# A change to a kernel

A Trainium2 kernel in raw Bass. Each change is traced through the code before it is run; then its result is given, and at the end why.

## The inputs

From the reference program:

~~~python
kernel_name = 'mk_decoder_preln_d2_seqx_r8_e7a213'
~~~

The reference program's inputs, by name, type and shape:

~~~text
x: float32 [2, 512, 128]
ctx_1024: float32 [2, 77, 128]
mask_BxSxS2_bk1: bool [2, 512, 77]
mask_Bx1x1xS2_if1: int32 [2, 1, 1, 77]
L0_attn_W_in: float32 [384, 128]
L0_attn_W_out: float32 [128, 128]
L0_attn_W_g1: float32 [128, 128]
L0_attn_W_g2: float32 [128, 128]
L0_attn_ln_w: float32 [128]
L0_xattn_Wq: float32 [128, 128]
L0_xattn_bq: float32 [128]
L0_xattn_Wk: float32 [128, 128]
L0_xattn_bk: float32 [128]
L0_xattn_Wv: float32 [128, 128]
L0_xattn_bv: float32 [128]
L0_xattn_Wo: float32 [128, 128]
L0_xattn_bo: float32 [128]
L0_ffn_Wr: float32 [128, 8]
L0_ffn_br: float32 [8]
L0_ffn_W1: float32 [8, 128, 256]
L0_ffn_W3: float32 [8, 128, 256]
L0_ffn_W2: float32 [8, 256, 128]
L1_attn_Wq: float32 [128, 128]
L1_attn_bq: float32 [128]
L1_attn_Wk: float32 [128, 128]
L1_attn_bk: float32 [128]
L1_attn_Wv: float32 [128, 128]
L1_attn_bv: float32 [128]
L1_xattn_Wq: float32 [128, 128]
L1_xattn_bq: float32 [128]
L1_xattn_Wk: float32 [128, 128]
L1_xattn_bk: float32 [128]
L1_xattn_Wv: float32 [128, 128]
L1_xattn_bv: float32 [128]
L1_xattn_Wo: float32 [128, 128]
L1_xattn_bo: float32 [128]
L1_ffn_Wr: float32 [128, 8]
L1_ffn_W1: float32 [8, 128, 512]
L1_ffn_b1: float32 [8, 512]
L1_ffn_W2: float32 [8, 512, 128]
L1_ffn_b2: float32 [8, 128]
~~~

## The kernel

This version passes the check below. Parts that the changes do not touch are left out, as marked.

~~~python
from collections import namedtuple
from contextlib import ExitStack
import numpy as np
import concourse.bass as bass
from concourse import mybir
ALU = mybir.AluOpType
ACT = mybir.ActivationFunctionType
AX = mybir.AxisListType
F32 = mybir.dt.float32
F32R = mybir.dt.float32r
BF16 = mybir.dt.bfloat16
U32 = mybir.dt.uint32
I32 = mybir.dt.int32
U8 = mybir.dt.uint8
B, S, D = 2, 512, 128
P = 128
TPB = S // P
NT = B * TPB
KEYS, H, HD = 77, 16, 8
HK = H * KEYS
GH = 4
NG = H // GH
GF = GH * HD
GK = GH * KEYS
NJ = 3
REST = GK - 2 * P
JROWS = [P, P, 2 * REST]
JCOL = ((0, GK + REST), (P, GK + REST + P), (2 * P, 2 * P))
NM = 2 * NJ
NBLK = 2 * NG + NG // 2
MKEYS = ((0, 25), (25, 51), (51, KEYS))
MC = len(MKEYS)
MN = 26
NPAIR = NT // 2
HV = H - GH
def parted(l, i):
    return l == 0 or i >= 3
def partings(g):
    return sum(parted(n // NT, n % NT) for n in range(g))
E0, I0 = 8, 256
C0 = I0 // P
E1, I1 = 8, 512
C1 = I1 // P
CAP = int(S / E1 * 1.25)
SLOTS = E1 * CAP
NY = SLOTS // P
YT_AT = [-(-P * (k + 1) // CAP) + 1 for k in range(NY)]
MIX = P + 2 * E1
DPT_ORDER = [(0, 0), (0, 1), (1, 0), (0, 2), (1, 1), (1, 2), (0, 3), (1, 3), (0, 4), (1, 4)]
DPT_EARLY = 2
LEVELS = 8
EPS = 1e-5
BIG = 1024.0
XSCALE = float(HD) ** -0.5
ASCALE = float(D) ** -0.5
LN_X, LN_X0, LN_X0E, LN_F0, LN_ATT, LN_X1, LN_F1, LN_F1E = range(8)
LN_AT = {kb: n for n, kb in enumerate([
    (LN_X, 0), (LN_X, 1), (LN_X0, 0), (LN_X0E, 0), (LN_X0, 1), (LN_X0E, 1), (LN_F0, 0), (LN_F0, 1),
    (LN_ATT, 0), (LN_X1, 0), (LN_ATT, 1), (LN_X1, 1), (LN_F1, 0), (LN_F1, 1), (LN_F1E, 1)])}
def rows(k, b):
    if k in (LN_X0, LN_X0E) or (b and k in (LN_F1, LN_F1E)):
        return b * TPB + (2 if k in (LN_X0E, LN_F1E) else 0), 2
    return b * TPB, TPB
def norm_before(k, b):
    k = {LN_F1E: LN_F1, LN_X0E: LN_X0}.get(k, k)
    return max([n + 1 for (_, bb), n in LN_AT.items() if bb == b and n < LN_AT[k, b]], default=0)
def x0_unit(u):
    return LN_X0E if u % 2 else LN_X0, u // 2
def queries(l, b):
    return NPAIR * l + b
O_BANK = (1, 3, 5, 6)
OUT_BANK = (0, 2, 5, 6)
def block_at(j, k):
    return NG * j + k if j < 2 else 2 * NG + k // 2
def mask_at(j, k):
    return 2 * j + k % 2
def pair_bank(p):
    return 3 if p == NPAIR - 1 else 6
UNITS = [(b, e) for b in range(B) for e in range(E0)]
def down_bank(i):
    return 6 if i == len(UNITS) - 1 else 4
LEVEL_BANK = ((5, 6), (7, 4))
LG_BANK, Q_BANK = (1, 7), (0, 2)
VREP_AT = (((3, 0), (1, 0), (2, 0)), ((6, 0), (6, 2 * P), (7, 0)))
A_TILES = ((0,), (1, 3), (2,))
A_COLS = (S, S, 2 * P)
A_PLACE = {0: (0, 0), 1: (1, 0), 3: (1, 3 * P), 2: (2, 0)}
A_BANK = ((5, 6, 5, 6, 5, 6, 5), (5, 6, 7, 5, 6, 4, 6))
def columns(*parts):
    at, out = 0, {}
    for name, n in parts:
        out[name] = (at, n)
        at += n
    return out, at
EARLY, EARLY_N = columns(("ident", P), ("win", 3 * D), ("wg1", D), ("wg2", D), ("wout", D), ("lnw", 1))
FIRST_N = P + 3 * D
GLA_MASK_N = P + (LEVELS - 1) * P // 2
WORK, WORK_N = columns(
# ... lines 99 to 106 left out
HALF, HALF_N = columns(("ident", P), ("below", P), ("ones", P), ("future", P), ("maskout", GH * MN))
FILL_START = 14
FILL_LEVELS = (2, 3)
FILL_GLA = (5, 4)
FILL_ROUTING = (6, 4, 3)
FILL_OTHER = 6
def program(nc, x, early, glamask, work, half, padmask, keymask, keyrows, ffn0, ffn1, out):
    ctx = ExitStack()
    with ctx:
        def sb(name, shape, dt=F32):
            return ctx.enter_context(nc.sbuf_tensor(name, shape, dt))
        X = sb("X", [P, NT, D])
        N = sb("N", [P, NT, D])
# ... lines 120 to 135 left out
        grstd = sb("grstd", [P, NT])
        def wk(name, lo=0, n=None):
            at, size = WORK[name]
            return work_sb[:, at + lo:at + (size if n is None else lo + n)]
        def ea(name, lo=0, n=None):
            at, size = EARLY[name]
            return early_sb[:, at + lo:at + (size if n is None else lo + n)]
        def hf(name, rows=P):
            at, size = HALF[name]
            return half_sb[0:rows, at:at + size].bitcast(BF16)
        def arena(name, cols):
            offset = -(-nc.sbuf_base // 32) * 32
            return sb(name, [P, cols]), offset
# ... lines 149 to 154 left out
        yT = region_a[:, ndp:ndp + nyt].rearrange("p (b n) -> p b n", b=B)
        yhi = nc.alloc_sbuf_tensor_at("yhi", [P, B, NY, D], F32R, offset=offset_a + 4 * (ndp + nyt))
        ylo = nc.alloc_sbuf_tensor_at("ylo", [P, B, NY, D], F32R, offset=offset_a + 4 * (ndp + 2 * nyt))
# ... lines 158 to 161 left out
        ffn1_sb = region_e[:, :].rearrange("p (e m i) -> p e m i", e=E1, m=2)
# ... lines 163 to 182 left out
        qT = sb("qT", [P, B, S])
# ... lines 184 to 197 left out
        wslot = sb("wslot", [P, B, NY])
# ... lines 199 to 215 left out
        h1 = region_d[:, nx:nx + nh].rearrange("p (i c n) -> p i c n", i=2, c=C1)
        vrep_sb = region_d[:, 0:B * NJ * 2 * D].rearrange("p (b j n) -> p b j n", b=B, j=NJ)
        banks = ctx.enter_context(nc.psum_tensor("banks", [P, 8, 512], F32))
        bank = [banks[:, i, :] for i in range(8)]
# ... lines 220 to 232 left out
        s = namedtuple("Signals", names)(*[ctx.enter_context(nc.semaphore(n)) for n in names])
# ... lines 234 to 237 left out
        ident = ea("ident")
        def total(level, b):
            if level == 0:
                return seq(decay, b)
            at = sum(NT * P >> i for i in range(1, level))
            n = S >> level
            return totals[:, at + b * n:at + (b + 1) * n]
        def totalled(level, b):
            return b * (LEVELS - 1) + level
        def rows_made(b, j, half_):
            return b * TPB * (1 + half_) + j + 1
        @block.sync
        def _(sp):
            sp.dma_start(X[:, 0:TPB, :], x[0].rearrange("(j p) d -> p j d", p=P)).then_inc(s.x_in0, 16)
            sp.dma_start(early_sb[:, 0:FIRST_N], early[:, 0:FIRST_N]).then_inc(s.early_in, 16)
            sp.dma_start(X[:, TPB:NT, :], x[1].rearrange("(j p) d -> p j d", p=P)).then_inc(s.x_in1, 16)
            sp.dma_start(early_sb[:, FIRST_N:], early[:, FIRST_N:]).then_inc(s.rest_in, 16)
            sp.dma_start(glam[:, 0:GLA_MASK_N], glamask).then_inc(s.glam_in, 16)
            sp.dma_start(work_sb[:, :], work).then_inc(s.work_in, 16)
            sp.wait_ge(s.work_in, 16)
            sp.dma_start(ffn0_sb[:, :, :, :], ffn0.rearrange("p (e m i) -> p e m i", e=E0, m=3)).then_inc(s.ffn0_in, 16)
            sp.wait_ge(s.gu, C0 * len(UNITS))
            sp.dma_start(ffn1_sb[:, :, :, :], ffn1.rearrange("p (e m i) -> p e m i", e=E1, m=2)).then_inc(s.ffn1_in, 16)
            for b in range(B):
                sp.wait_ge(s.final, b + 1)
                sp.dma_start(out[b].rearrange("(j p) d -> p j d", p=P),
                             X[:, b * TPB:(b + 1) * TPB, :]).then_inc(s.out_done, 16)
            sp.wait_ge(s.out_done, 16 * B)
        @block.gpsimd
        def _(pool):
            pool.memset(A, 0.0).then_inc(s.A_zero, 1)
            pool.wait_ge(s.early_in, 16)
            pool.wait_ge(s.rest_in, 16)
            pool.dma_start(half_sb[:, :], half).then_inc(s.half_in, 16)
            pool.dma_start(keymask_sb[:, :], keymask).then_inc(s.masks_in, 16)
            pool.dma_start(keyrows_sb[:, :, :], keyrows).then_inc(s.masks_in, 16)
            pool.wait_ge(s.x_in1, 16)
            pool.dma_start(padmask_sb[:, :], padmask).then_inc(s.masks_in, 16)
            pool.memset(minus[:, :], -1.0 / P).then_inc(s.minus, 1)
            for b in range(B):
                pool.wait_ge(s.f_ready, b + 1)
                for lv in range(1, LEVELS):
                    if lv > 1:
                        pool.wait_ge(s.tot_step, totalled(lv - 1, b))
                    t = total(lv - 1, b).rearrange("p (n two) -> p n two", two=2)
                    pool.tensor_tensor(total(lv, b), t[:, :, 0], t[:, :, 1], ALU.mult).then_inc(s.tot_step, 1)
            for lv in range(1, LEVELS):
                for b in range(B):
# ... lines 286 to 293 left out
                    right = t[:, :, 1].rearrange("p (n one) -> p n one", one=1).broadcast_to([P, S // (2 * seg), seg])
                    pool.tensor_tensor(kv, kv, right, ALU.mult).then_inc(s.ks_step, 1)
            pool.wait_ge(s.work_in, 16)
            pool.wait_ge(s.kT_ready, 1)
            def key_blocks(l, b):
                pool.tensor_tensor(
                    kblk[:, l, b, :].rearrange("p (h k) -> p h k", h=GH),
                    kT[:, l, b * KEYS:(b + 1) * KEYS].rearrange("p (one k) -> p one k", one=1).broadcast_to([P, GH, KEYS]),
                    wk("headmask").rearrange("p (h one) -> p h one", one=1).broadcast_to([P, GH, KEYS]), ALU.mult).then_inc(s.kblk_ready, 1)
            def values(l, b):
                pool.wait_ge(s.vr_kept, NJ * (b + 1))
                m = wk("summask") if l == 0 else rowm1[:, b, :, :].rearrange("p m f -> p (m f)")
                pool.tensor_tensor(
                    vblk[:, l, b, :, :].rearrange("p j (g f) -> p j g f", g=NG // 2),
                    vrep_sb[:, b, :, l * D:(l + 1) * D].rearrange("p j (g f) -> p j g f", g=NG // 2),
                    m.rearrange("p (j one f) -> p j one f", j=NJ, one=1).broadcast_to([P, NJ, NG // 2, 2 * GF]), ALU.mult).then_inc(s.vb_ready, 1)
            for l in range(2):
                for b in range(B):
                    key_blocks(l, b)
            values(0, 0)
            def add_bias(l, b):
                pool.wait_ge(s.bo_ready, 1)
                pool.wait_ge(s.normed, TPB * (LN_AT[LN_X1 if l else LN_X0E, b] + 1))
                xs = X[:, b * TPB:(b + 1) * TPB, :]
                bo = wk("bo1" if l else "bo0").rearrange("p (one d) -> p one d", one=1).broadcast_to([P, TPB, D])
                pool.tensor_tensor(xs, xs, bo, ALU.add).then_inc(s.x_bias, 1)
            def attention(b):
                pool.wait_ge(s.a_max, b + 1)
                pool.partition_all_reduce(gmax[:, b:b + 1], amax[:, b, 3:4], P, bass.bass_isa.ReduceOp.max).then_inc(s.a_gmax, 1)
                pool.wait_ge(s.a_sum, b + 1)
                pool.partition_all_reduce(gsum[:, b:b + 1], asum[:, b, 3:4], P, bass.bass_isa.ReduceOp.add).then_inc(s.a_gsum, 1)
            pool.dma_start(whi[:, :, :], ffn0.rearrange("p (e m i) -> p e (m i)", e=E0, m=3)[:, :, 0:2 * I0]).then_inc(s.w_hi, 16)
            add_bias(0, 0)
# ... lines 327 to 342 left out
            add_bias(1, 1)
            pool.tensor_copy(mix[:, :, 0:P], ident.rearrange("p (one c) -> p one c", one=1).broadcast_to([P, NT, P])).then_inc(s.mix, 1)
            for n, (b, t, m) in enumerate(((0, 0, TPB), (1, 0, 2), (1, 2, 2))):
                pool.wait_ge(s.n_hi, n + 1)
# ... lines 347 to 349 left out
        def _(act):
            def ln_rstd(k, b):
                i = LN_AT[k, b]
                moments, logvar, rstd = moments2[:, i % 2], logvar2[:, i % 2], rstd2[:, i % 2]
                act.wait_ge(s.moments, i + 1)
                if i >= 2:
                    act.wait_ge(s.normed, TPB * (i - 1))
                n = rows(k, b)[1]
                act.activation(logvar[:, 0:n], moments[:, 0:n, 1], ACT.Ln, bias=tiny[:, 0:1]).then_inc(s.logvar, 1)
                act.wait_ge(s.logvar, i + 1)
                act.activation(rstd[:, 0:n], logvar[:, 0:n], ACT.Exp, scale=-0.5).then_inc(s.rstd, 1)
            def ln_out(k, b):
                act.wait_ge(s.turned, LN_AT[k, b] + 1)
                if k == LN_F0:
                    act.copy(xhi[:, b, :], bank[7][:, :]).then_inc(s.x_hi, 1)
                t, n = rows(k, b)
                act.copy(nT[:, t * P:(t + n) * P], bank[7][:, 0:n * P]).then_inc(s.nT, 1)
# ... lines 367 to 388 left out
            def value_rows(b, js):
                for j in js:
                    k, at = VREP_AT[b][j]
                    act.wait_ge(s.vrep, NJ * b + max(i for i in range(NJ) if VREP_AT[b][i][0] == k) + 1)
                    act.copy(vrep_sb[:, b, j, :], bank[k][:, at:at + 2 * D]).then_inc(s.vr_kept, 1)
# ... lines 394 to 403 left out
            def gla_rstd(u):
                act.wait_ge(s.g_moments, u + 1)
                act.activation(glogvar[:, 2 * u:2 * u + 2], gmoments[:, 2 * u:2 * u + 2, 1], ACT.Ln, bias=tiny[:, 0:1]).then_inc(s.g_logvar, 1)
                act.wait_ge(s.g_logvar, u + 1)
                act.activation(grstd[:, 2 * u:2 * u + 2], glogvar[:, 2 * u:2 * u + 2], ACT.Exp, scale=-0.5).then_inc(s.g_rstd, 1)
            def gla_turned(u):
                act.wait_ge(s.og_T, u + 1)
                act.copy(pair(g1T, u), bank[4][:, 0:2 * P]).then_inc(s.ogT_ready, 1)
            def query0(u):
                act.wait_ge(s.q_mm, u + 1)
                if u == 0:
                    act.wait_ge(s.bq_scaled, 1)
                act.activation(qT[:, u // 2, (u % 2) * 2 * P:(u % 2 + 1) * 2 * P], bank[7 if u else 0][:, 0:2 * P], ACT.Identity,
                               bias=bqs[:, 0:1], scale=XSCALE).then_inc(s.xq_ready, 1)
            def norm_hi(k, b):
                act.wait_ge(s.normed, TPB * (LN_AT[k, b] + 1))
                t, n = rows(k, b)
                act.copy(xhi[:, b, (t % TPB) * P:(t % TPB + n) * P], N[:, t:t + n, :].rearrange("p j d -> p (j d)")).then_inc(s.n_hi, 1)
            def query1(b):
                act.wait_ge(s.q_mm, queries(1, b) + 1)
                act.wait_ge(s.score, TPB * (b + 1))
                act.activation(qT[:, b, :], bank[7 if b else 5][:, :], ACT.Identity, bias=bqs[:, 1:2], scale=XSCALE).then_inc(s.xq_ready, 1)
            def turned_probs(l, i, j):
                g = l * NT + i
                buf, t, r = g // 2 % 2, g % 2, JROWS[j]
                if t == 0 and j == 0 and g // 2 >= 2:
                    act.wait_ge(s.pv, g // 2 - 1)
                act.wait_ge(s.pT, NJ * g + j + 1)
                at, n = block_at(j, 0), NG if j < 2 else NG // 2
                act.copy(ptT[buf][0:r, at:at + n, t, :],
                         bank[4 + (NJ * g + j) % 2][0:r, 0:n * P].rearrange("p (c q) -> p c q", c=n)).then_inc(s.pT_ready, 1)
            def inverse(n):
                act.wait_ge(s.pv, n + 1)
                act.activation(logsum[:, :], bank[pair_bank(n % NPAIR)][:, 2 * P:4 * P], ACT.Ln).then_inc(s.log_r, 1)
                act.wait_ge(s.log_r, n + 1)
                if n:
                    act.wait_ge(s.heads_r, n)
                act.activation(rsum[:, :], logsum[:, :], ACT.Exp, scale=-1.0).then_inc(s.rsum_r, 1)
# ... lines 442 to 459 left out
            def router_exp(b):
                cf = coef[:, b * TPB:(b + 1) * TPB, :]
                act.wait_ge(s.b_shift, b + 1)
                act.activation(cf, cf, ACT.Exp).then_inc(s.b_exp, 1)
            def probs_exp(l, i):
                g = l * NT + i
                act.wait_ge(s.probs_ready, g + 1)
                n = (HV if parted(l, i) else H) * KEYS
                act.activation(probs[:, g % 2, 0:n], probs[:, g % 2, 0:n], ACT.Exp).then_inc(s.exp_ready, 1)
            def last_heads(l, i):
                g = l * NT + i
                act.wait_ge(s.rmax, g + 1)
                if g >= 2:
                    act.wait_ge(s.pT, NJ * (g - 1))
                for h in range(GH):
                    last = act.activation(probs[:, g % 2, (HV + h) * KEYS:(HV + h + 1) * KEYS], bank[NG - 1][:, h * KEYS:(h + 1) * KEYS],
                                          ACT.Exp, bias=rowmax[:, g % 2, HV + h:HV + h + 1])
                last.then_inc(s.high, 1)
# ... lines 478 to 595 left out
            def dispatched(b, halves):
                for hf_ in halves:
                    act.wait_ge(s.xd, 2 * b + hf_ + 1)
                    act.copy(xd[:, 4 * hf_:4 * hf_ + 4, b, :],
                             bank[6 * b + hf_][:, 0:4 * CAP].rearrange("p (e c) -> p e c", e=4)).then_inc(s.xd_ready, 1)
            ln_rstd(LN_F1, 1)
            ln_rstd(LN_F1E, 1)
# ... lines 603 to 607 left out
            def turned_slots(n):
                b, k = DPT_ORDER[n]
                act.wait_ge(s.dpT, n + 1)
                act.copy(dpT[:, b, k, :, :].rearrange("p (m j) c -> p m (j c)", m=2), banks[:, 0:2, 0:2 * MIX]).then_inc(s.dpT_ready, 1)
            dispatched(0, (0, 1))
            turned_slots(0)
            dispatched(1, (0,))
            turned_slots(1)
            for it in range(E1):
                for c in (2, 3):
                    act.wait_ge(s.h_mm, 2 * it + 2)
                    if it >= 2 and c == 2:
                        act.wait_ge(s.y_mm, it - 1)
                    last = act.activation(h1[:, it % 2, c, :], bank[3][:, (c % 2) * B * CAP:(c % 2 + 1) * B * CAP], ACT.Relu,
                                          bias=wk("b1", it * C1 + c, 1))
                last.then_inc(s.h_act, 1)
                if it == 0:
                    dispatched(1, (1,))
                turned_slots(it + DPT_EARLY)
            for b in range(B):
                act.wait_ge(s.comb, b + 1)
                act.copy(qT[:, b, :], bank[6 + b][:, :]).then_inc(s.out_T, 1)
        @block.vector
        def _(dve):
            def ln_stats(k, b, src):
                i = LN_AT[k, b]
                if i >= 2:
                    dve.wait_ge(s.normed, TPB * (i - 1))
                t, n = rows(k, b)
                for j in range(n):
                    last = dve.bn_stats(stats2[:, i % 2, j, :], src[:, t + j, :])
                last.then_inc(s.stats, 1)
            def ln_aggregate(k, b):
                i = LN_AT[k, b]
                stats, moments = stats2[:, i % 2], moments2[:, i % 2]
                n = rows(k, b)[1]
                dve.wait_ge(s.stats, i + 1)
                for j in range(n):
                    last = dve.bn_aggr(moments[:, j, :], stats[:, j, :])
                last.then_inc(s.moments, 1)
            def ln_moments(k, b, src):
                ln_stats(k, b, src)
                ln_aggregate(k, b)
            def ln_norm(k, b, src):
                i = LN_AT[k, b]
                moments, rstd = moments2[:, i % 2], rstd2[:, i % 2]
                dve.wait_ge(s.rstd, i + 1)
                if norm_before(k, b):
                    dve.wait_ge(s.turned, norm_before(k, b))
                t, n = rows(k, b)
                for j in range(n):
                    dve.tensor_scalar(N[:, t + j, :], src[:, t + j, :], moments[:, j, 0:1],
                                      rstd[:, j:j + 1], ALU.subtract, ALU.mult).then_inc(s.normed, TPB // n)
            def ln(k, b, src):
                ln_moments(k, b, src)
                ln_norm(k, b, src)
# ... lines 664 to 673 left out
            for b in range(B):
                dve.wait_ge(s.p_v, b + 1)
                dve.tensor_copy(seq(v, b), bank[3][:, :]).then_inc(s.v_ready, 1)
                dve.wait_ge(s.sigq, b + 1)
                dve.tensor_tensor(seq(qp, b), bank[Q_BANK[b]][:, :], seq(sig, b), ALU.mult).then_inc(s.q_ready, 1)
            dve.wait_ge(s.glam_in, 16)
            dve.wait_ge(s.A_zero, 1)
            for lv in range(LEVELS):
                for b in range(B):
                    i = B * lv + b
                    dve.wait_ge(s.level_mm, i + 1)
                    if lv == 0:
                        dve.wait_ge(s.f_ready, b + 1)
                        dve.tensor_tensor(seq(qp, b), seq(qp, b), seq(decay, b), ALU.mult).then_inc(s.qp_step, 1)
                    else:
                        seg = 1 << (lv - 1)
# ... lines 690 to 694 left out
                        left = left.rearrange("p (n one) -> p n one", one=1).broadcast_to([P, S // (2 * seg), seg])
                        dve.tensor_tensor(qv, qv, left, ALU.mult).then_inc(s.qp_step, 1)
                    if lv:
                        dve.wait_ge(s.level_kept, i - B + 1)
# ... lines 699 to 710 left out
                if lv == 3:
                    dve.wait_ge(s.w_mm, 1)
                    dve.tensor_tensor(woutc[:, :], wln[:, :], bank[2][:, 2 * D:3 * D], ALU.add).then_inc(s.w_c, 1)
            dve.wait_ge(s.bo_mm, 1)
            bo = work_sb[:, WORK["bo0"][0]:WORK["bo0"][0] + 2 * D]
            dve.tensor_tensor(bo, bo, bank[3][:, 0:2 * D], ALU.add).then_inc(s.bo_ready, 1)
            for c in range(3):
                for b in range(B):
# ... lines 719 to 731 left out
            def key_masks():
                dve.tensor_scalar(keep1[:, :, :], keyrows_sb[:, :, :], 0.0, None, ALU.not_equal).then_inc(s.rowm, 1)
                dve.tensor_scalar(maskrow[:, :], keymask_sb[:, :], 0.0, -1e18, ALU.is_equal, ALU.mult).then_inc(s.maskrow, 1)
                dve.wait_ge(s.rowm, 1)
                for b in range(B):
                    dve.tensor_tensor(
                        rowm1[:, b, :, :], wk("summask").rearrange("p (j f) -> p j f", j=NM),
                        keep1[:, b, :].rearrange("p (j one) -> p j one", one=1).broadcast_to([P, NM, GF]),
                        ALU.mult).then_inc(s.rowm, 1)
            def gated(u):
                dve.wait_ge(s.o_ready, u + 1)
                dve.wait_ge(s.gate_ready, u // 2 + 1)
                dve.tensor_tensor(pair(og, u), bank[O_BANK[u]][:, 0:2 * P], pair(gate, u), ALU.mult).then_inc(s.og_ready, 1)
            def gla_moments(u):
                dve.wait_ge(s.og_ready, u + 1)
                for t in (2 * u, 2 * u + 1):
                    last = dve.bn_stats(gstats[:, t, :], tile(og, t))
                last.then_inc(s.g_stats, 1)
                dve.wait_ge(s.g_stats, u + 1)
                for t in (2 * u, 2 * u + 1):
                    last = dve.bn_aggr(gmoments[:, t, :], gstats[:, t, :])
                last.then_inc(s.g_moments, 1)
            def add_gla(u):
                dve.wait_ge(s.p_out, u + 1)
                dve.wait_ge(s.g_rstd, u + 1)
                for j in range(2):
                    t = 2 * u + j
                    last = dve.scalar_tensor_tensor(out=X[:, t, :], in0=bank[OUT_BANK[u]][:, j * P:(j + 1) * P],
                                                    scalar=grstd[:, t:t + 1], in1=X[:, t, :], op0=ALU.mult, op1=ALU.add)
                last.then_inc(s.x_gla, 1)
            def x0_moments(u):
                dve.wait_ge(s.x_gla, u + 1)
                ln_moments(*x0_unit(u), X)
# ... lines 765 to 776 left out
            def router(k, b):
# ... lines 778 to 781 left out
                if k == 0:
                    dve.tensor_tensor(logits[:, tb, :], lg, wk("br0").rearrange("p (one e) -> p one e", one=1).broadcast_to([P, TPB, E0]),
                                      ALU.add).then_inc(s.logit, 1)
                    dve.wait_ge(s.logit, b + 1)
                    lg = logits[:, tb, :]
# ... lines 787 to 804 left out
            def softmax_two(b):
                tb = slice(b * TPB, (b + 1) * TPB)
                dve.wait_ge(s.ediff, b + 1)
                dve.tensor_scalar(two[:, 2, tb], two[:, 1, tb], 1.0, None, ALU.add).then_inc(s.one, 1)
                dve.wait_ge(s.one, b + 1)
                dve.reciprocal(two[:, 0, tb], two[:, 2, tb]).then_inc(s.w1, 1)
                dve.wait_ge(s.w1, b + 1)
                dve.tensor_tensor(two[:, 2, tb], two[:, 0, tb], two[:, 1, tb], ALU.mult).then_inc(s.w2, 1)
                dve.wait_ge(s.w2, b + 1)
                for r, w in ((0, 0), (1, 2)):
# ... lines 815 to 817 left out
                dve.wait_ge(s.coef_p, b + 1)
                dve.tensor_tensor(coef[:, tb, :], sel[:, 0, tb, :], sel[:, 1, tb, :], ALU.add).then_inc(s.coef, 1)
            def chosen(b):
                tb = slice(b * TPB, (b + 1) * TPB)
                dve.tensor_tensor(selh[:, tb, :], sel[:, 0, tb, :], sel[:, 1, tb, :], ALU.add).then_inc(s.selh, 1)
            def softmax_all(b):
                tb = slice(b * TPB, (b + 1) * TPB)
                dve.wait_ge(s.b_exp, b + 1)
                dve.tensor_reduce(two[:, 0, tb], coef[:, tb, :], AX.X, ALU.add).then_inc(s.b_sum, 1)
                dve.wait_ge(s.b_sum, b + 1)
                dve.reciprocal(two[:, 1, tb], two[:, 0, tb]).then_inc(s.b_rec, 1)
                dve.wait_ge(s.b_rec, b + 1)
                dve.tensor_tensor(coef[:, tb, :], coef[:, tb, :], two[:, 1, tb].rearrange("p (j one) -> p j one", one=1).broadcast_to([P, TPB, E1]),
                                  ALU.mult).then_inc(s.b_prob, 1)
            def coef_parts(b):
                tb = slice(b * TPB, (b + 1) * TPB)
                dve.wait_ge(s.b_prob, b + 1)
                dve.tensor_copy(mix[:, tb, P:P + E1], coef[:, tb, :]).then_inc(s.c_hi, 1)
                dve.wait_ge(s.c_hi, b + 1)
                dve.tensor_tensor(mix[:, tb, P + E1:MIX], coef[:, tb, :], mix[:, tb, P:P + E1], ALU.subtract).then_inc(s.c_lo, 1)
            def slot_weight(n):
                b, k = DPT_ORDER[n]
                dve.wait_ge(s.dpT_ready, n + 1)
                if n >= 2:
                    dve.wait_ge(s.w_slot, n - 1)
                dve.tensor_tensor(wpart[:, n % 2, :, :], dpT[:, b, k, :, P:MIX],
                                  wk("slotof", k * 2 * E1, 2 * E1).rearrange("p (one e) -> p one e", one=1).broadcast_to([P, TPB, 2 * E1]),
                                  ALU.mult).then_inc(s.w_part, 1)
                dve.wait_ge(s.w_part, n + 1)
                dve.tensor_reduce(wslot[:, b, k:k + 1], wpart[:, n % 2, :, :].rearrange("p j e -> p (j e)"), AX.X, ALU.add).then_inc(s.w_slot, 1)
            def weighted_rows(k):
                dve.wait_ge(s.yt, k + 1)
                for b in range(B):
                    dve.wait_ge(s.w_slot, DPT_ORDER.index((b, k)) + 1)
                    dve.tensor_scalar(yhi[:, b, k, :], bank[5][:, b * D:(b + 1) * D], wslot[:, b, k:k + 1], None, ALU.mult).then_inc(s.y_hi, 1)
                    dve.wait_ge(s.y_hi, B * k + b + 1)
                    dve.scalar_tensor_tensor(out=ylo[:, b, k, :], in0=bank[5][:, b * D:(b + 1) * D], scalar=wslot[:, b, k:k + 1],
                                             in1=yhi[:, b, k, :], op0=ALU.mult, op1=ALU.subtract).then_inc(s.y_lo, 1)
            def slots_of(b):
                tb = slice(b * TPB, (b + 1) * TPB)
                dve.wait_ge(s.pos, b + 1)
                dve.wait_ge(s.selh, b + 1)
                dve.scalar_tensor_tensor(out=slot[:, tb, :], in0=selh[:, tb, :], scalar=-BIG,
                                         in1=bank[4][:, 0:TPB * E1].rearrange("p (j e) -> p j e", j=TPB),
                                         op0=ALU.mult, op1=ALU.add).then_inc(s.slot, 1)
            def dispatch_rows(b, tiles, experts=(0, E1)):
                dve.wait_ge(s.slot, b + 1)
                lo, hi = experts
                for j in range(b * TPB + tiles[0], b * TPB + tiles[1]):
                    dve.tensor_tensor(disp[:, j, lo:hi, :],
                                      wk("slots").rearrange("p (one c) -> p one c", one=1).broadcast_to([P, hi - lo, CAP]),
                                      slot[:, j, lo:hi].rearrange("p (e one) -> p e one", one=1).broadcast_to([P, hi - lo, CAP]),
                                      ALU.is_equal).then_inc(s.disp, 1)
            def attention(b, part):
                if part == 0:
                    dve.wait_ge(s.a_v, b + 1)
                    dve.tensor_tensor(av_sb[:, b * TPB:(b + 1) * TPB, :], bank[A_BANK[b][2]][:, :].rearrange("p (j d) -> p j d", j=TPB),
                                      wk("abv").rearrange("p (one d) -> p one d", one=1).broadcast_to([P, TPB, D]),
                                      ALU.add).then_inc(s.av_ready, 1)
                elif part == 1:
                    for k, n in enumerate(A_COLS):
# ... lines 879 to 882 left out
                elif part == 2:
                    dve.wait_ge(s.a_exp, 3 * b + 3)
                    dve.tensor_reduce(asum[:, b, 3:4], asum[:, b, 0:3], AX.X, ALU.add).then_inc(s.a_sum, 1)
                else:
                    dve.wait_ge(s.a_gsum, b + 1)
# ... lines 888 to 891 left out
                    dve.scalar_tensor_tensor(out=xs, in0=bank[A_BANK[b][6]][:, :], scalar=rtot[:, b:b + 1], in1=xs,
                                             op0=ALU.mult, op1=ALU.add).then_inc(s.x_att, 1)
            def heads(l, p):
                n = l * NPAIR + p
                dve.wait_ge(s.rsum_r, n + 1)
                if n >= 2:
                    dve.wait_ge(s.wo, n - 1)
                dve.tensor_tensor(headsT[:, n % 2, :], bank[pair_bank(p)][:, 0:2 * P], rsum[:, :], ALU.mult).then_inc(s.heads_r, 1)
            def residual(l, p):
                n = l * NPAIR + p
                dve.wait_ge(s.wo, n + 1)
                dve.wait_ge(s.x_bias, B * l + 2 * p // TPB + 1)
                xs = X[:, 2 * p:2 * p + 2, :].rearrange("p j d -> p (j d)")
                dve.tensor_tensor(xs, xs, bank[7][:, 0:2 * P], ALU.add).then_inc(s.x_res, 1)
            def cross(l):
                for i in range(NT + 2):
# ... lines 908 to 911 left out
                    if i < NT:
# ... lines 913 to 927 left out
                        dve.tensor_tensor(
                            probs[:, g % 2, 0:m * GK].rearrange("p (m h k) -> p m h k", m=m, h=GH), sc[:, 0:m],
                            mx[:, 0:m].rearrange("p m (h one) -> p m h one", one=1).broadcast_to([P, m, GH, KEYS]),
                            ALU.add).then_inc(s.probs_ready, 1)
                    if 5 <= i < NT and i % 2:
                        residual(l, (i - 5) // 2)
# ... lines 934 to 971 left out
            for i in range(len(UNITS) + 1):
                if i < len(UNITS):
                    for c in range(C0):
                        u = C0 * i + c
                        dve.wait_ge(s.act, u + 1)
                        if i >= 2:
                            dve.wait_ge(s.down, i - 1)
                        dve.tensor_tensor(hid[:, i % 2, c, :], bank[2 * (u % 2) + 1][:, :], gact[:, u % 2, :], ALU.mult).then_inc(s.hid, 1)
                        if (i, c) == (0, 1):
                            dve.wait_ge(s.x_res, NPAIR)
# ... lines 982 to 1037 left out
            softmax_all(1)
            coef_parts(1)
            for n in range(DPT_EARLY):
                slot_weight(n)
            for it in range(E1 + 2):
                if it < E1:
                    dve.wait_ge(s.h_mm, 2 * it + 1)
                    if it >= 2:
                        dve.wait_ge(s.y_mm, it - 1)
                    for c in range(2):
                        last = dve.tensor_scalar(h1[:, it % 2, c, :], bank[2][:, c * B * CAP:(c + 1) * B * CAP],
                                                 wk("b1", it * C1 + c, 1), 0.0, ALU.add, ALU.max)
                    last.then_inc(s.h_dve, 1)
                if 1 <= it <= E1:
                    slot_weight(it - 1 + DPT_EARLY)
                for k in range(NY):
                    if YT_AT[k] == it:
                        weighted_rows(k)
                if 1 <= it <= E1:
                    e = it - 1
                    dve.wait_ge(s.y_mm, e + 1)
                    dve.tensor_scalar(yT[:, :, e * CAP:(e + 1) * CAP], bank[4][:, 0:B * CAP].rearrange("p (b c) -> p b c", b=B),
                                      wk("b2", e, 1), None, ALU.add).then_inc(s.y_ready, 1)
            for b in range(B):
                dve.wait_ge(s.out_rows, b + 1)
                xs = X[:, b * TPB:(b + 1) * TPB, :].rearrange("p j d -> p (j d)")
                dve.tensor_tensor(xs, xs, bank[b][:, :], ALU.add).then_inc(s.final, 1)
        @block.tensor
        def _(pe):
            def mm(o, l, r, start=True, stop=True, **kw):
                return pe.matmul(o, lhsT=l, rhs=r, start=start, stop=stop, **kw)
            def warm(n, o):
                for _ in range(n):
                    mm(o[:, 0:512], hf("ident"), half_sb[:, 0:512].bitcast(BF16))
            def ln(k, b, residuals=0):
                i = LN_AT[k, b]
                if i:
                    pe.wait_ge(s.nT, i)
                if residuals:
                    pe.wait_ge(s.x_res, residuals)
                t, n = rows(k, b)
                for j in range(n):
                    pe.wait_ge(s.normed, TPB * i + (j + 1) * TPB // n)
                    last = pe.transpose(bank[7][:, j * P:(j + 1) * P], N[:, t + j, :], ident)
                last.then_inc(s.turned, 1)
            def turned(k, b):
                pe.wait_ge(s.nT, LN_AT[k, b] + 1)
# ... lines 1085 to 1188 left out
            def gla_turn(u):
                pe.wait_ge(s.level_kept, B * LEVELS)
                pe.wait_ge(s.og_ready, u + 1)
                if u:
                    pe.wait_ge(s.ogT_ready, u)
                for j in range(2):
                    last = pe.transpose(bank[4][:, j * P:(j + 1) * P], tile(og, 2 * u + j), ident)
                last.then_inc(s.og_T, 1)
            def gla_out(u):
                pe.wait_ge(s.ogT_ready, u + 1)
                pe.wait_ge(s.state_ready, 3 * B)
                pe.wait_ge(s.w_c, 1)
                for j in range(2):
                    last = mm(bank[OUT_BANK[u]][:, j * P:(j + 1) * P], tile(g1T, 2 * u + j), woutc[:, :])
                last.then_inc(s.p_out, 1)
            def query0(u):
                turned(*x0_unit(u))
                if u == 2:
                    pe.wait_ge(s.vr_kept, NJ * B)
                mm(bank[7 if u else 0][:, 0:2 * P], wk("wq0"), pair(nT, u)).then_inc(s.q_mm, 1)
            def query1(b):
                turned(LN_X1, b)
                mm(bank[7 if b else 5][:, :], wk("wq1"), seq(nT, b)).then_inc(s.q_mm, 1)
            def router(l, b):
                turned(LN_F1 if l else LN_F0, b)
                for j in range(TPB):
                    last = mm(bank[4 + b][:, j * E0:(j + 1) * E0], tile(nT, b * TPB + j), wk(f"wr{l}"))
                last.then_inc(s.r_mm, 1)
# ... lines 1217 to 1317 left out
            def project(l, p):
                n = l * NPAIR + p
                pe.wait_ge(s.heads_r, n + 1)
                if n:
                    pe.wait_ge(s.x_res, n)
                pe.wait_ge(s.xq_ready, queries(1, B) if l else queries(1, 0))
                pe.wait_ge(s.nT, LN_AT[LN_X1 if l else LN_X0E, 1] + 1 + (p >= 2))
                for t in range(2):
                    last = mm(bank[7][:, t * P:(t + 1) * P], headsT[:, n % 2, t * P:(t + 1) * P], wk(f"wo{l}"))
                last.then_inc(s.wo, 1)
# ... lines 1328 to 1401 left out
            def positions(b):
                pe.wait_ge(s.selh, b + 1)
                for j in range(TPB):
                    for i in range(j + 1):
                        last = mm(bank[4][:, j * E1:(j + 1) * E1], hf("below") if i == j else hf("ones"), selh[:, b * TPB + i, :],
                                  start=(i == 0), stop=(i == j))
                last.then_inc(s.pos, 1)
# ... lines 1409 to 1482 left out
            def dispatch(b, tiles, halves=(0, 1)):
                for j in range(*tiles):
                    t = b * TPB + j
                    pe.wait_ge(s.n_lo, 1 if b == 0 else 2 + j // 2)
                    pe.wait_ge(s.disp, rows_made(b, j, halves[-1]))
                    for half_ in halves:
                        for part in (xhi, xlo):
                            last = mm(bank[6 * b + half_][:, 0:4 * CAP], tile(part[:, b, :], j),
                                      disp[:, t, 4 * half_:4 * half_ + 4, :].rearrange("p e c -> p (e c)"),
                                      start=(j == 0 and part is xhi), stop=(j == TPB - 1 and part is xlo))
                        if j == TPB - 1:
                            last.then_inc(s.xd, 1)
            def turn_slots(n):
                b, k = DPT_ORDER[n]
                if n == 0:
                    pe.wait_ge(s.mix, 1)
                else:
                    pe.wait_ge(s.dpT_ready, n)
                pe.wait_ge(s.c_lo, b + 1)
                for j in range(TPB):
                    t = b * TPB + j
                    last = mm(bank[j // 2][:, (j % 2) * MIX:(j % 2 + 1) * MIX],
                              disp[:, t, :, :].rearrange("p e c -> p (e c)")[:, k * P:(k + 1) * P], mix[:, t, :])
                last.then_inc(s.dpT, 1)
            def combine(b, k):
                pe.wait_ge(s.dpT_ready, DPT_ORDER.index((b, k)) + 1)
                for y, ready in ((yhi, s.y_hi), (ylo, s.y_lo)):
                    pe.wait_ge(ready, B * k + b + 1)
                    last = mm(bank[6 + b][:, :].rearrange("p (j t) -> p j t", j=TPB), y[:, b, k, :], dpT[:, b, k, :, 0:P],
                              start=(k == 0 and y is yhi), stop=(k == NY - 1 and y is ylo))
                if k == NY - 1:
                    last.then_inc(s.comb, 1)
# ... lines 1515 to 1531 left out
            for it in range(E1 + 2):
                if it < E1:
                    if it % 4 == 0:
                        pe.wait_ge(s.xd_ready, 2 * B - 1 + it // 4)
                    for c in range(C1):
                        if it and c == 0:
                            pe.wait_ge(s.h_dve, it)
                        if it and c == 2:
                            pe.wait_ge(s.h_act, it)
                        last = mm(bank[2 + c // 2][:, (c % 2) * B * CAP:(c % 2 + 1) * B * CAP], ffn1_sb[:, it, 0, c * P:(c + 1) * P],
                                  xd[:, it, :, :].rearrange("p b c -> p (b c)"))
                        if c % 2:
                            last.then_inc(s.h_mm, 1)
                    if it == 0:
                        dispatch(1, (2, TPB), (1,))
                if it < E1:
                    turn_slots(it + DPT_EARLY)
                for k in range(NY):
                    if YT_AT[k] == it:
                        pe.wait_ge(s.y_ready, it - 1)
                        if k:
                            pe.wait_ge(s.y_lo, B * k)
                        for b in range(B):
                            last = pe.transpose(bank[5][:, b * D:(b + 1) * D], yT[:, b, k * P:(k + 1) * P], ident)
                        last.then_inc(s.yt, 1)
                if 1 <= it <= E1:
                    e = it - 1
                    pe.wait_ge(s.h_dve, it)
                    pe.wait_ge(s.h_act, it)
                    if e:
                        pe.wait_ge(s.y_ready, e)
                    for c in range(C1):
                        last = mm(bank[4][:, 0:B * CAP], ffn1_sb[:, e, 1, c * P:(c + 1) * P], h1[:, e % 2, c, :],
                                  start=(c == 0), stop=(c == C1 - 1))
                    last.then_inc(s.y_mm, 1)
                for k in range(NY):
                    if YT_AT[k] == it:
                        for b in range(B):
                            combine(b, k)
            for b in range(B):
                pe.wait_ge(s.out_T, b + 1)
                for j in range(TPB):
                    last = pe.transpose(bank[b][:, j * P:(j + 1) * P], qT[:, b, j * P:(j + 1) * P], ident)
                last.then_inc(s.out_rows, 1)
def key_groups(a):
    out = np.zeros((NG, GF, MC) + a.shape[1:], a.dtype)
    for c, (lo, hi) in enumerate(MKEYS):
        out[:, 0:hi - lo, c] = a[lo:hi]
    return out.reshape(P, -1)
def constants():
    r = np.arange(P)
    levels = [np.eye(P, dtype=np.float32)]
    for lv in range(1, LEVELS):
        seg = 1 << (lv - 1)
        query = r[r // seg % 2 == 1]
        levels.append((r[:, None] // seg + 1 == query[None, :] // seg).astype(np.float32))
    head = (r[:, None] % GF // HD == np.arange(GH)[None, :]).astype(np.float32)
    rows = np.zeros((P, NM, GH, HD), np.float32)
# ... lines 1590 to 1595 left out
    both = lambda n, base=0.0: np.broadcast_to(np.arange(n, dtype=np.float32) + np.float32(base), (P, n))
    half = np.zeros((P, HALF_N), np.float32)
    def put(name, a):
        at, n = HALF[name]
        half[:a.shape[0], at:at + n] = a
# ... lines 1601 to 1604 left out
    put("maskout", np.tile(-1e18 * np.eye(GF, MN), (NG, GH)))
    return np.concatenate(levels, 1), head, rows.reshape(P, -1), both, (half.view(np.uint32) >> 16).astype(np.uint16)
def kernel(**a):
# ... lines 1608 to 1610 left out
    levels, head, rows, both, half = constants()
    row = lambda v: np.broadcast_to(v.reshape(1, -1), (P, v.size))
    col = lambda v: v.reshape(P, 1)
    def pack(index, total, values):
        out = np.zeros((P, total), np.float32)
        for name, (at, n) in index.items():
            out[:, at:at + n] = values[name]
        return out
# ... lines 1619 to 1621 left out
    ctxT = [np.tile(a["ctx_1024"][b].T, (1, 3)) for b in range(B)]
    work = pack(WORK, WORK_N, {
# ... lines 1624 to 1635 left out
        "slotof": np.tile((np.arange(SLOTS).reshape(NY, P).T[:, :, None] // CAP == np.arange(E1)), (1, 1, 2)).reshape(P, -1)})
# ... lines 1637 to 1648 left out
    args = [nc.dram_tensor(f"in_{n}", v.shape, mybir.dt.from_np(v.dtype), kind="ExternalInput").ap() for n, v in arrays.items()]
    out = nc.dram_tensor("out", (B, S, D), F32, kind="ExternalOutput").ap()
# ... lines 1651 to 1654 left out
~~~

## The check

Each version is built for the chip and then run in the instruction-level simulator with its race detector on. The run must end, and the outputs must be finite and agree with the reference within bounds. A version can fail by a data race, a semaphore race, a deadlock, NaN or inf, wrong values, a read of memory that it has not written, or a refusal by the build. The simulator fills memory that was never written with NaN and refuses most reads of bytes that still belong to an earlier tile.

## Change 1, to the kernel above

~~~diff
--- before.py
+++ after.py
@@ -48,6 +48,12 @@
 MIX = P + 2 * E1
 DPT_ORDER = [(0, 0), (0, 1), (1, 0), (0, 2), (1, 1), (1, 2), (0, 3), (1, 3), (0, 4), (1, 4)]
 DPT_EARLY = 2
+def y_bank(e):
+    return 2 if e == E1 - 1 else 4
+SPLIT_AT = 3
+YT_BANK = ((5, 5), (5, 5), (5, 5), (5, 4), (3, 2))
+END_BANK = (0, 1, 5, 3)
+HALF_S = S // 2
 LEVELS = 8
 EPS = 1e-5
 BIG = 1024.0
@@ -258,11 +264,12 @@
             sp.dma_start(ffn0_sb[:, :, :, :], ffn0.rearrange("p (e m i) -> p e m i", e=E0, m=3)).then_inc(s.ffn0_in, 16)
             sp.wait_ge(s.gu, C0 * len(UNITS))
             sp.dma_start(ffn1_sb[:, :, :, :], ffn1.rearrange("p (e m i) -> p e m i", e=E1, m=2)).then_inc(s.ffn1_in, 16)
-            for b in range(B):
-                sp.wait_ge(s.final, b + 1)
-                sp.dma_start(out[b].rearrange("(j p) d -> p j d", p=P),
-                             X[:, b * TPB:(b + 1) * TPB, :]).then_inc(s.out_done, 16)
-            sp.wait_ge(s.out_done, 16 * B)
+            for u in range(2 * B):
+                j = u % 2 * 2
+                sp.wait_ge(s.final, u + 1)
+                sp.dma_start(out[u // 2].rearrange("(j p) d -> p j d", p=P)[:, j:j + 2, :],
+                             X[:, 2 * u:2 * u + 2, :]).then_inc(s.out_done, 16)
+            sp.wait_ge(s.out_done, 16 * 2 * B)
         @block.gpsimd
         def _(pool):
             pool.memset(A, 0.0).then_inc(s.A_zero, 1)
@@ -624,9 +631,15 @@
                 if it == 0:
                     dispatched(1, (1,))
                 turned_slots(it + DPT_EARLY)
-            for b in range(B):
+            for k in range(SPLIT_AT, NY):
+                for b in range(B):
+                    act.wait_ge(s.yt, B * k + b + 1)
+                    act.wait_ge(s.w_slot, DPT_ORDER.index((b, k)) + 1)
+                    act.mul(yhi[:, b, k, :], bank[YT_BANK[k][b]][:, b * D:(b + 1) * D], wslot[:, b, k:k + 1]).then_inc(s.y_hi, 1)
+            for u in range(2 * B):
+                b, half_ = u // 2, slice(u % 2 * HALF_S, (u % 2 + 1) * HALF_S)
                 act.wait_ge(s.comb, b + 1)
-                act.copy(qT[:, b, :], bank[6 + b][:, :]).then_inc(s.out_T, 1)
+                act.copy(qT[:, b, half_], bank[6 + b][:, half_]).then_inc(s.out_T, 1)
         @block.vector
         def _(dve):
             def ln_stats(k, b, src):
@@ -846,12 +859,14 @@
                 dve.wait_ge(s.w_part, n + 1)
                 dve.tensor_reduce(wslot[:, b, k:k + 1], wpart[:, n % 2, :, :].rearrange("p j e -> p (j e)"), AX.X, ALU.add).then_inc(s.w_slot, 1)
             def weighted_rows(k):
-                dve.wait_ge(s.yt, k + 1)
                 for b in range(B):
+                    y = bank[YT_BANK[k][b]][:, b * D:(b + 1) * D]
+                    dve.wait_ge(s.yt, B * k + b + 1)
                     dve.wait_ge(s.w_slot, DPT_ORDER.index((b, k)) + 1)
-                    dve.tensor_scalar(yhi[:, b, k, :], bank[5][:, b * D:(b + 1) * D], wslot[:, b, k:k + 1], None, ALU.mult).then_inc(s.y_hi, 1)
+                    if k < SPLIT_AT:
+                        dve.tensor_scalar(yhi[:, b, k, :], y, wslot[:, b, k:k + 1], None, ALU.mult).then_inc(s.y_hi, 1)
                     dve.wait_ge(s.y_hi, B * k + b + 1)
-                    dve.scalar_tensor_tensor(out=ylo[:, b, k, :], in0=bank[5][:, b * D:(b + 1) * D], scalar=wslot[:, b, k:k + 1],
+                    dve.scalar_tensor_tensor(out=ylo[:, b, k, :], in0=y, scalar=wslot[:, b, k:k + 1],
                                              in1=yhi[:, b, k, :], op0=ALU.mult, op1=ALU.subtract).then_inc(s.y_lo, 1)
             def slots_of(b):
                 tb = slice(b * TPB, (b + 1) * TPB)
@@ -1050,18 +1065,21 @@
                     last.then_inc(s.h_dve, 1)
                 if 1 <= it <= E1:
                     slot_weight(it - 1 + DPT_EARLY)
-                for k in range(NY):
+                for k in range(SPLIT_AT):
                     if YT_AT[k] == it:
                         weighted_rows(k)
                 if 1 <= it <= E1:
                     e = it - 1
                     dve.wait_ge(s.y_mm, e + 1)
-                    dve.tensor_scalar(yT[:, :, e * CAP:(e + 1) * CAP], bank[4][:, 0:B * CAP].rearrange("p (b c) -> p b c", b=B),
+                    dve.tensor_scalar(yT[:, :, e * CAP:(e + 1) * CAP], bank[y_bank(e)][:, 0:B * CAP].rearrange("p (b c) -> p b c", b=B),
                                       wk("b2", e, 1), None, ALU.add).then_inc(s.y_ready, 1)
-            for b in range(B):
-                dve.wait_ge(s.out_rows, b + 1)
-                xs = X[:, b * TPB:(b + 1) * TPB, :].rearrange("p j d -> p (j d)")
-                dve.tensor_tensor(xs, xs, bank[b][:, :], ALU.add).then_inc(s.final, 1)
+                for k in range(SPLIT_AT, NY):
+                    if YT_AT[k] == it:
+                        weighted_rows(k)
+            for u in range(2 * B):
+                dve.wait_ge(s.out_rows, u + 1)
+                xs = X[:, 2 * u:2 * u + 2, :].rearrange("p j d -> p (j d)")
+                dve.tensor_tensor(xs, xs, bank[END_BANK[u]][:, 0:2 * P], ALU.add).then_inc(s.final, 1)
         @block.tensor
         def _(pe):
             def mm(o, l, r, start=True, stop=True, **kw):
@@ -1546,32 +1564,39 @@
                         dispatch(1, (2, TPB), (1,))
                 if it < E1:
                     turn_slots(it + DPT_EARLY)
-                for k in range(NY):
-                    if YT_AT[k] == it:
-                        pe.wait_ge(s.y_ready, it - 1)
-                        if k:
-                            pe.wait_ge(s.y_lo, B * k)
-                        for b in range(B):
-                            last = pe.transpose(bank[5][:, b * D:(b + 1) * D], yT[:, b, k * P:(k + 1) * P], ident)
-                        last.then_inc(s.yt, 1)
+                def slots_turned():
+                    for k in range(NY):
+                        if YT_AT[k] == it:
+                            pe.wait_ge(s.y_ready, it - 1)
+                            if 0 < k <= SPLIT_AT:
+                                pe.wait_ge(s.y_lo, B * k)
+                            for b in range(B):
+                                pe.transpose(bank[YT_BANK[k][b]][:, b * D:(b + 1) * D], yT[:, b, k * P:(k + 1) * P], ident).then_inc(s.yt, 1)
+                if it != E1:
+                    slots_turned()
                 if 1 <= it <= E1:
                     e = it - 1
                     pe.wait_ge(s.h_dve, it)
                     pe.wait_ge(s.h_act, it)
-                    if e:
+                    if 0 < e < E1 - 1:
                         pe.wait_ge(s.y_ready, e)
                     for c in range(C1):
-                        last = mm(bank[4][:, 0:B * CAP], ffn1_sb[:, e, 1, c * P:(c + 1) * P], h1[:, e % 2, c, :],
+                        last = mm(bank[y_bank(e)][:, 0:B * CAP], ffn1_sb[:, e, 1, c * P:(c + 1) * P], h1[:, e % 2, c, :],
                                   start=(c == 0), stop=(c == C1 - 1))
                     last.then_inc(s.y_mm, 1)
+                if it == E1:
+                    slots_turned()
                 for k in range(NY):
-                    if YT_AT[k] == it:
+                    if it == YT_AT[k] < E1:
                         for b in range(B):
                             combine(b, k)
-            for b in range(B):
-                pe.wait_ge(s.out_T, b + 1)
-                for j in range(TPB):
-                    last = pe.transpose(bank[b][:, j * P:(j + 1) * P], qT[:, b, j * P:(j + 1) * P], ident)
+            for k in range(SPLIT_AT, NY):
+                for b in range(B):
+                    combine(b, k)
+            for u in range(2 * B):
+                pe.wait_ge(s.out_T, u + 1)
+                for j in range(2):
+                    last = pe.transpose(bank[END_BANK[u]][:, j * P:(j + 1) * P], qT[:, u // 2, (u % 2 * 2 + j) * P:(u % 2 * 2 + j + 1) * P], ident)
                 last.then_inc(s.out_rows, 1)
 def key_groups(a):
     out = np.zeros((NG, GF, MC) + a.shape[1:], a.dtype)
~~~

### Trace

1. Hunks in order.
 - Constants: `y_bank(e)` (2 for e=7, else 4), `SPLIT_AT = 3`, `YT_BANK`, `END_BANK = (0, 1, 5, 3)`, `HALF_S = 256`.
 - sync: four output DMAs, gated by `final` 1..4; `out_done` reaches 64.
 - ACT: writes `yhi` for k=3,4 with `act.mul`, and copies `qT` in four halves.
 - DVE `weighted_rows`: `yt` is waited per b, the bank comes from `YT_BANK`, and `yhi` is written only for k<3.
 - DVE loop: k=3,4 move after the yT write, yT reads `y_bank(e)`, and there are four final adds.
 - PE: `yt` rises per transpose, `slots_turned` comes after the down product at it=8, the last y product goes to bank 2, combines for k=3,4 move past the loop, and there are four turning units at the end.

2. Numbers. CAP = int(64*1.25) = 80, SLOTS = 640, NY = 5. `YT_AT` is [3, 5, 6, 8, 9], from ceilings 2, 4, 5, 7, 8 plus one. The loop runs it = 0..9.

3. Does the y product for e=7 in bank 2 meet a reader? At it=7 the h products use bank 2 columns 0:320. DVE reads them and raises `h_dve` to 8. At it=8 PE runs `pe.wait_ge(s.h_dve, it)` with 8 and then writes bank 2. There are no h products at it=8, so this is ordered. The dropped `y_ready` wait for e=7 covered bank 4, which e=7 no longer writes. For e=6 the wait is still `y_ready` 6.

4. k=3 turns at it=8. PE waits `y_ready` 7, so experts 0..6 are in yT, and slots 384..511 end in expert 6. It also waits `y_lo` 6, which frees bank 5 from k=2. Transpose b=0 goes to bank 5 (yt 7) and b=1 to bank 4 (yt 8). DVE's last read of bank 4 was e=6, closed by `y_ready` 7. ACT may start on bank 5 at yt 7 while PE writes bank 4; these are different banks, so the two do not collide, and DVE reads bank 5 only after `y_hi` 7, which ACT's read raises.

5. k=4 turns at it=9. `y_ready` 8 closes DVE's read of bank 2, and `h_act` 8 (waited at it=8) closes ACT's read of bank 3. The destinations are bank 3 (yt 9) and bank 2 (yt 10), again separate. `y_lo` is not waited, but neither bank held k=3 rows. That closes.

6. Now k=0, 1, 2, where `YT_BANK[k]` is (5, 5). Before the change, both transposes came first and `last.then_inc(s.yt, 1)` rose once; DVE waited `k + 1`. Now PE runs at it=3:
 - transpose to bank 5 columns 0:128, then `yt` = 1;
 - transpose to bank 5 columns 128:256, then `yt` = 2.

 DVE at it=3 in `weighted_rows(0)`, b=0, runs `dve.wait_ge(s.yt, B * k + b + 1)`, that is 1. It then waits `w_slot` 1 and reads bank 5 columns 0:128 with `tensor_scalar`. Does anything hold that read until the second transpose is done?
 - `w_slot` is DVE's own and long past 1.
 - `slot_weight(4)` waits `dpT_ready` 5, which comes from PE's `turn_slots(4)` at it=2, before either transpose.
 - `h_mm` 7 comes from PE before the transposes.
 - The next wait that names the second transpose is `yt` 2, met only at b=1, after both b=0 reads.

 Nothing orders PE's second write against DVE's b=0 reads.

7. Does it matter that the columns are disjoint? The Trainium skill's PSUM page says a TensorE write and a VectorE read in one bank and quadrant at once raise a collision even at disjoint columns, so guarding goes by bank. Both accesses span all 128 partitions of bank 5. PE has no wait between its two transposes, so the second may be streaming when DVE starts. The same shape recurs at it=5 (yt 3) and it=6 (yt 5). The kernel's `value_rows` waits for the highest product in the same bank, with `max(i ... VREP_AT[b][i][0] == k)`, which is the guard now missing here.

8. `y_hi` has two writers. DVE raises it to 1..6 and ACT to 7..10. ACT's first increment follows yt 7, which PE raises after waiting `y_lo` 6, itself after DVE's `y_hi` 6. PE's waits for `y_hi` up to 6 lie in combines at it=3, 5, 6, earlier in its stream. Different increments cannot meet a wait.

9. ACT operands. `act.mul` reads fp32 PSUM with a [P,1] scale in SBUF and writes `yhi` in SBUF, all places ScalarE may use. `wslot` (0,3) is waited at 7 and (1,4) at 10. DVE forms `ylo` from the stored `yhi` after `y_hi`, so the split remains consistent. Whether the builder's `mul` takes a tensor scale is not shown; activation scales may be [P,1] pointers.

10. Progress at the tail. DVE at it=8 raises `y_ready` 8 before `weighted_rows(3)`, so PE at it=9 is not blocked by it. ACT finishes `turned_slots(9)` at it=7, then waits yt 7, which needs `y_ready` 7 only. Combines for k=3,4 wait `y_hi` and `y_lo` up to 10, which ACT and DVE supply without needing combines. No cycle appears.

11. Accumulation. Combine runs for k=0, 1, 2 at it=3, 5, 6, since `it == YT_AT[k] < E1` excludes 8 and 9; then k=3, 4 run after the loop. Each k runs once, start at k=0 and stop at k=4. Banks 6 and 7 hold one group each. ACT reads bank 6 after comb 1 while PE may write bank 7.

12. The end. Banks 0 and 1 were last read by ACT for `dpT_ready` 10, waited in combine(1,4). Bank 5 was last read for `y_lo` 7 (combine(0,3)), bank 3 for `y_lo` 9 (combine(0,4)). Each unit has its own bank and raises `out_rows` after both transposes, so DVE's add never shares a bank with PE. Tiles 2u, 2u+1 match batch u//2 and j = 0 or 2 in the DMA. This part is sound.

13. Weighing. Values, counts and progress hold. The fault is step 6: for k=0, 1, 2 the per-b `yt` releases DVE onto bank 5 while PE's second transpose into bank 5 is unordered with it. It is first met at it=3, k=0. An order-based detector that counts bank conflicts should report it; the remaining doubt is whether the check judges by bank or by bytes. The forecast is a data race on PSUM bank 5.

Verdict before the run: it fails with a data race (chance of passing: 20 in 100).

### Result

The version failed with a data race.

~~~text
PsumBankConflict: PSUM bank conflict (core 0): DVE READ(banks) and the earlier PE WRITE(banks) both use PSUM bank 5, partitions 0-31, and nothing orders them: the earlier instruction is PE instruction #1296 and engine DVE is only synchronized with PE instructions through #1295.
Prior Instruction I-3733 :  PE Matmult out=[dt.float32@banks_set+2688:[[4096, 128], [1, 128]]] in=[dt.float32@early_sb_set:[[897, 128], [1, 128]], dt.float32@region_a_set+6400:[[12032, 128], [1, 128]]] start_tensor_calc=True stop_tensor_calc=True is_transpose=True tile_size=(128, 128) tile_position=(0, 0)  update:S[yt]++1
Current Instruction I-1813 : DVE TensorScalarPtr wait:S[w_slot]>=1 out=[dt.float32r@yhi_50_set:[[1280, 128], [1, 128]]] in=[dt.float32@banks_set+2560:[[4096, 128], [1, 128]], dt.float32@wslot_set:[[10, 128], [1, 1]]] op0=AluOpType.mult reverse0=False op1=AluOpType.bypass reverse1=False apply_transpose=False is_tensor_scalar_addr=False is_scalar_tensor_tensor=False is_tensor_tensor_scan=False negate_second_output=False  update:S[y_hi]++1
~~~

## Trying a fix

Step 6 found this: DVE I-1813, `TensorScalarPtr` after `w_slot` 1, reads bank 5 ordered only through PE #1295, the first transpose; PE #1296 (I-3733) is the second, into offset 2688. A repair can make `weighted_rows` count both transposes where they share a bank, k below `SPLIT_AT`; k=3 and k=4 use separate banks.

~~~diff
--- before.py
+++ after.py
@@ -862,5 +862,5 @@
                 for b in range(B):
                     y = bank[YT_BANK[k][b]][:, b * D:(b + 1) * D]
-                    dve.wait_ge(s.yt, B * k + b + 1)
+                    dve.wait_ge(s.yt, B * k + (B if k < SPLIT_AT else b + 1))
                     dve.wait_ge(s.w_slot, DPT_ORDER.index((b, k)) + 1)
                     if k < SPLIT_AT:
~~~

For k=0, 1, 2 DVE now waits `yt` 2, 4, 6 before its first read, so both writes to bank 5 are complete. PE issues both transposes without needing those reads, so no cycle appears. The ACT reads for k=3, 4 and the end units recount as ordered by bank. The remaining risk is a fault at the tail that the early stop hid, such as one in `act.mul` or in a left-out line. Chance of passing: 89 in 100.

The patched version passed the check.

The run confirms that the one-line patch passes the check; the patched version was not run on a chip. It cures the fault: for k=0, 1, 2 both transposes into bank 5 finish before the first DVE read. It gives up only the overlap of that read with the second transpose, which was the fault itself. The per-b waits for k=3 and 4, the ACT share of `yhi` and the split tail remain.

## Why change 1 failed

The deciding rule is in the Trainium skill's PSUM page: two engines are kept apart by bank and quadrant, not by address. In the earlier kernel `last.then_inc(s.yt, 1)` with a wait of `k + 1` put both transposes before either read.

A chip would be harmed if the accesses overlap: the page gives `PSUM_COLLISION`, status 1004, and wrong data for the reader.

The trace in hindsight. The forecast was right. Steps 6 and 7 decided it, and both hold. Recounted: CAP 80, `YT_AT` [3, 5, 6, 8, 9], and `yt` 7 to 10 for k = 3 and 4. The doubt in step 13, whether the check judges by bank or by bytes, is settled: by bank, within a group of partitions (the message names partitions 0-31), and not by bytes. Step 9 left open whether `mul` takes a tensor scale; the patched version was built with it and passed, so it does. Step 7 found the same shape at k=1 and k=2, where the patched version's waits of 4 and 6 remove it. Step 10 says that `yt` 7 needs `y_ready` 7 only, which leaves out waits: in PE's stream it also comes after the waits for `y_lo` 6, `h_dve` 8 and `h_act` 8. DVE and ACT supply all of these before they need `yt` 7, so the step's conclusion holds.

To carry over. When a semaphore increment is moved from the last of several PSUM writes to each of them, check for every write whether a later one goes to the same bank and quadrant, and let the reader on another engine wait for the last such write that nothing else orders after the read, even where the columns are disjoint.
